# A change to a kernel

A Trainium2 kernel in raw Bass. Each change is traced through the code before it is run; then its result is given, and at the end why.

## The inputs

From the reference program:

~~~python
kernel_name = 'mk_gnn_preln_d4_gnn_r8_b4bd47'
~~~

The reference program's inputs, by name, type and shape:

~~~text
x: float32 [12500, 64]
src: int32 [200000]
dst: int32 [200000]
edge_attr_32: float32 [200000, 32]
edge_type_9: int32 [200000]
L0_gnn_weights: float32 [3, 18, 64, 64]
L0_gnn_biases: float32 [3, 18, 64]
L1_gnn_W: float32 [768, 64]
L1_gnn_b: float32 [64]
L1_gnn_gamma: float32 [64]
L1_gnn_beta: float32 [64]
L3_gnn_We: float32 [64, 32]
L3_gnn_be: float32 [64]
L3_gnn_W1: float32 [64, 64]
L3_gnn_b1: float32 [64]
L3_gnn_W2: float32 [64, 64]
L3_gnn_b2: float32 [64]
~~~

## The kernel

This version passes the check below. Parts that the changes do not touch are left out, as marked.

~~~python
import concourse.bass as bass
from concourse import mybir
from contextlib import ExitStack
FP32 = mybir.dt.float32
BF16 = mybir.dt.bfloat16
FP16 = mybir.dt.float16
I32 = mybir.dt.int32
ALU = mybir.AluOpType
ACT = mybir.ActivationFunctionType
AX = mybir.AxisListType
P = 128
NODES, F, EDGES, EDGE_F, REL = 12500, 64, 200000, 32, 9
NT = -(-NODES // P)
NPAD = NT * P
LAST = NPAD - 1
TILES = 1568
EPAD = TILES * P
GRP = 4
GROUPS = TILES // GRP
# ... lines 20 to 28 stand in the diff
LANE_BITS = 11
DIST_BITS = 5
DST_BLKS = TILES // 32
BLK = 32
BLKS = LANE // BLK
# ... lines 34 to 38 left out
CH = 7
NCH = NT // CH
# ... lines 41 to 45 left out
def wait(eng, s, value):
    if not (isinstance(value, int) and value <= 0):
        eng.wait_ge(s, value)
def at(i, g, par):
    return i + g // par, g % par
def pipeline(eng, par, *stages):
    depth, iters = len(stages) - 1, GROUPS // par
    def body(i, first=False, last=False):
        if first:
            for g in range(depth):
                for j in range(g + 1):
                    stages[j](*at(0, g - j, par))
        for g in range(par):
            for j, stage in enumerate(stages):
                if not (last and g + depth - j >= par):
                    stage(*at(i, g + depth - j, par))
    body(0, first=True)
    with eng.Fori(1, iters - 1) as i:
        body(i)
    body(iters - 1, last=True)
# ... lines 66 to 75 stand in the diff
        return GRP - (g in self.at)
    def landed(self, i, g):
        mine = [h for h in range(g % RING, self.unroll, RING)]
        each = sum(self.columns(h) for h in mine)
        return (i * each + sum(self.columns(h) for h in mine if h <= g)) * 16
    def share(self, i, g, lanes):
        j = next(k for k, last in enumerate(self.at) if last >= g)
        first = self.at[j - 1] + 1 if j else 0
        length = self.at[j] - first + 1
        k, quads = g - first, lanes // 4
        todo = []
        if isinstance(i, int) and i == 0 and j == 0 and k < length - 3:
            todo.append((0, 0, 4 * (k * quads // (length - 3)), 4 * ((k + 1) * quads // (length - 3))))
        if not (isinstance(i, int) and i * self.m + j + 1 == self.n):
# ... lines 90 to 101 stand in the diff
    with eng.Fori(1, NCH // 2) as j:
        for q in range(2):
            one(j, q)
def build(nc, x3, srcL, dstL, dstprev, typeL, attrT, w0, w1, b1r, gam, bet,
          weT, g1T, g1b, g2T, out):
    ctx = ExitStack()
    with ctx:
# ... lines 109 to 114 left out
        def sem(name):
            return ctx.enter_context(nc.semaphore(name))
        def sems(name, n):
            return [sem(f"{name}{i}") for i in range(n)]
        bank = [ctx.enter_context(nc.psum_tensor(f"bank{i}", [P, 512], FP32)) for i in range(8)]
# ... lines 120 to 122 left out
        r3 = nc.dram_tensor("r3", [EPAD, F], FP32).ap()
        dst_blocks, src_blocks = (nc.dram_tensor(f"{o}_blocks", [N_BLK, ROW], FP32).ap() for o in ("dst", "src"))
        XF = sb("X", [P, NT * F])
        X = XF[:, :].rearrange("p (a f) -> p a f", f=F)
        HY = sb("HY", [P, 2 * NT * F])
        H = HY[:, 0:NT * F].rearrange("p (a f) -> p a f", f=F)
# ... lines 129 to 132 left out
            {"row": sb(f"row_{o}", [P, TILES], I32), "gate": sb(f"gate_{o}", [P, TILES], BF16),
             "same": sb(f"same_{o}", [P, 1]), "chain": sb(f"chain_{o}", [P, 1]),
             "first_end": sb(f"first_end_{o}", [P, 1], I32)} for o in ("dst", "src"))
# ... lines 136 to 139 left out
        ident = sb("ident", [P, P])
# ... lines 141 to 153 left out
        end_i = sb("end_i", [P, NT + 2 * CH], I32)
# ... lines 155 to 172 left out
        pool_passed, pe_passed, sp_passed, act_passed = (
            sem("pool_passed"), sem("pe_passed"), sem("sp_passed"), sem("act_passed"))
# ... lines 175 to 178 left out
        with ExitStack() as st:
            def tmp(name, shape, dt=FP32):
                return st.enter_context(nc.sbuf_tensor(unique(name), shape, dt))
# ... lines 182 to 195 left out
                def _(sp):
                    sp.dma_start(src_i, srcL).then_inc(ldi, 16)
                    sp.dma_start(dst_i, dstL).then_inc(ldi, 16)
                    sp.dma_start(type_i, typeL).then_inc(ldi, 16)
                    sp.dma_start(dstprev_i[:, :], dstprev).then_inc(ldi, 16)
# ... lines 201 to 279 left out
                    step(dve.scalar_tensor_tensor(by_dst["row"][:, 0:TILES], ia, float(NT), ib, ALU.mult, ALU.add))
# ... lines 281 to 328 left out
            last = tmp("last", [P, 1], I32)
# ... lines 330 to 334 left out
            def sort_keys(dve):
                n, at, swap_no = [0], [0], [0]
# ... lines 337 to 458 left out
            with nc.Block() as block:
# ... lines 460 to 484 left out
                def _(pool):
                    pool.wait_ge(blocks_out, 16)
                    pool.wait_ge(blocks_found, 1)
                    for m in range(NT):
                        row = dst_rows[0][:, m, :] if m < in_x else dst_rows[1][:, m - in_x, :]
# ... lines 490 to 503 left out
                def _(dve):
# ... lines 505 to 626 left out
                    def count(c):
                        q, nodes = c % 2, slice(c * CH, c * CH + CH)
                        dve.wait_ge(blk_in[q], (c // 2 + 1) * (CH * 16))
                        within(ring[:, q], thr[:, nodes], CH, src_got[:, nodes, :], blk_read)
                    def count_dst(c):
                        w = 2 * CH
                        nodes = slice(c * w, c * w + w)
# ... lines 634 to 651 left out
                    def src_gates():
                        gate, same = by_src["gate"], by_src["same"]
                        ids = run_work.bitcast(I32)
# ... lines 655 to 657 left out
                        step(dve.tensor_single_scalar(by_src["row"][:, 0:TILES], keys, 16383, ALU.bitwise_and))
# ... lines 659 to 745 left out
                def _(pe):
                    for o, (is_lo, is_hi, lanes, nb) in enumerate(((dst_is_lo, dst_is_hi, P, DST_BLKS),
                                                                   (blk_is_lo, blk_is_hi, SRC_LANES, BLKS))):
                        pe.wait_ge(heads_hot, o + 1)
                        for j in range(nb):
                            mm = pe.matmul(bank[3 + 3 * o][:, 0:NT], is_lo[0:lanes, j, :], is_hi[0:lanes, j, :],
# ... lines 752 to 762 left out
        with ExitStack() as st:
            def tmp(name, shape, dt=FP32):
                return st.enter_context(nc.sbuf_tensor(unique(name), shape, dt))
# ... lines 766 to 769 left out
            with nc.Block() as block:
# ... lines 771 to 810 left out
                def _(pe):
                    for o in range(2):
                        for b in range(2):
                            first = 1 if b == 0 else 0
                            sums = C[:, :, o * REL:o * REL + REL]
                            to = bank[2 + 2 * o + b]
                            pe.matmul(to[:, 0:KH].rearrange("p (a r) -> p a r", r=REL), shift[:, :],
                                      sums[:, b * half:b * half + half, :], start=True, stop=False)
                            mm = pe.matmul(to[:, first * REL:KH].rearrange("p (a r) -> p a r", r=REL),
                                           wrap[:, :], sums[:, b * half + first - 1:b * half + half - 1, :],
                                           start=False, stop=True)
                        mm.then_inc(nd_pe, 1)
                @block.scalar
# ... lines 824 to 839 stand in the diff
            parts = (slice(0, NT // 2), slice(NT // 2, NT))
            def wide(c, h):
                return col[c][:, h].unsqueeze(2).broadcast_to([P, NT // 2, F])
            with nc.Block() as block:
# ... lines 844 to 864 left out
                def _(act):
                    for k, h in enumerate(parts):
                        act.wait_ge(v, v0 + 3 * k + 3)
                        act.activation(SQ[:, h, :], H[:, h, :], ACT.Square).then_inc(a, 1)
                    for k, h in enumerate(parts):
                        act.wait_ge(v, v0 + 7 + k)
                        act.activation(col["t1"][:, h], col["t0"][:, h], ACT.Sqrt, bias=eps_c[:, :],
                                       scale=1.0 / F).then_inc(a, 1)
                @block.sync
                def _(sp):
                    if table is not None:
                        tv = table.rearrange("(p a) f -> p a f", p=P)
                        for k, h in enumerate(parts):
                            sp.wait_ge(v, v0 + 10 + 2 * k)
                            sp.dma_start(tv[:, h, :], H[:, h, :]).then_inc(ln_out, 16)
                        tables_out[0] += 1
                        sp.wait_ge(ln_out, tables_out[0] * 2 * 16)
        def relational():
# ... lines 883 to 887 left out
            with ExitStack() as st:
                def tmp(name, shape, dt=FP32):
                    return st.enter_context(nc.sbuf_tensor(unique(name), shape, dt))
# ... lines 891 to 913 left out
                with nc.Block() as block:
# ... lines 915 to 934 left out
                    def _(pe):
                        def transpose(m, k):
# ... lines 937 to 939 left out
                            for q in range(2):
                                mm = pe.matmul(bank[6 + k][:, q * P:q * P + P],
# ... lines 942 to 944 left out
                        def products(m, k):
# ... lines 946 to 948 left out
                            for c in range(3):
                                cols = slice(384 * c, 384 * c + 384)
                                terms = ((ones_b[:, :], b_parts), (hT[:, k, 0, :], w_00), (hT[:, k, 0, :], w_11),
                                         (hT[:, k, 1, :], w_20))
                                for q, (left, right) in enumerate(terms):
                                    mm = pe.matmul(bank[3 * k + c][:, 0:384], left, right[:, cols],
# ... lines 955 to 991 left out
                    def _(dve):
# ... lines 993 to 1006 left out
                        def halve(pair, b, n):
                            lo, width = ((9, 9), (4, 4), (2, 2), (1, 1))[n]
# ... lines 1009 to 1045 left out
        def carry_over(table, width, last, order, with_max=False):
# ... lines 1047 to 1049 left out
            with ExitStack() as st:
                def tmp(name, shape, dt=FP32):
                    return st.enter_context(nc.sbuf_tensor(unique(name), shape, dt))
# ... lines 1053 to 1056 left out
                with nc.Block() as block:
                    @block.tensor
                    def _(pe):
                        for q in range(parts):
                            pe.transpose(bank[0][0:sums, q * P:q * P + P], last[:, q * P:q * P + sums], ident[:, :])
                        for q, gate in enumerate((order["chain"], chain_max)[:parts]):
                            mm = pe.matmul(bank[1][:, q * P:q * P + P], gate[:, :].broadcast_to([P, P]), ident[:, :],
                                           start=True, stop=True)
                        mm.then_inc(up, 1)
                        for q in range(parts):
                            pe.wait_ge(run, before["run"] + q + 2)
                            pe.transpose(bank[2 + q][:, 0:sums], total[0:sums, q, 0:P], ident[0:sums, 0:sums]
                                         ).then_inc(down, 1)
                    @block.scalar
                    def _(act):
                        act.wait_ge(up, before["up"] + 1)
                        act.activation(lasts[0:sums, 0:parts * P], bank[0][0:sums, 0:parts * P], ACT.Copy
                                       ).then_inc(joined, 1)
# ... lines 1075 to 1091 left out
                    def _(pool):
                        at = bass.IndirectOffsetOnAxis(order["first_end"][:, 0:1], 0)
                        pool.indirect_dma_start(ends[:, :], None, table, at, bounds_check=EPAD - 1, oob_is_err=True
                                                ).then_inc(rows_in, 16)
                        pool.wait_ge(fixed, before["fixed"] + parts)
                        pool.indirect_dma_start(table, at, ends[:, :], None, bounds_check=EPAD - 1, oob_is_err=True
                                                ).then_inc(put, 16)
                        pool.wait_ge(put, before["put"] + 16)
# ... lines 1100 to 1102 left out
        gathered = sems("gathered", RING)
        side_f_in, side_turned, side_i_in, side_out, side_in = (
            sem("side_f"), sem("side_turned"), sem("side_i"), sem("side_out"), sem("side_in"))
        side_list = nc.dram_tensor("side_list", [3 * 56, P], I32).ap()
        rows_sp, rows_act = sems("rows_sp", 3), sems("rows_act", 3)
        rows_sp_2, rows_act_2 = sems("rows_sp_2", 3), sems("rows_act_2", 3)
        edge_max, edge_sum, edge_attr = Apart("max", by_dst), Apart("sum", by_src), Apart("attr", by_dst)
        before = {"max": (0, [0] * RING, 0, 0),
                  "sum": (1, [edge_max.landed(edge_max.iters - 1, edge_max.unroll - RING + r) for r in range(RING)],
                          edge_max.m, 0)}
        before["attr"] = (2, [before["sum"][1][r] + edge_sum.landed(edge_sum.iters - 1, edge_sum.unroll - RING + r)
# ... lines 1114 to 1120 stand in the diff
                                apart.order["row"][:, g * GRP + GRP - 1:TILES:apart.unroll * GRP]).then_inc(side_f_in, 1)
        def turn_list(pe, apart, side_f, turn, copies):
            pe.wait_ge(side_f_in, copies + apart.m)
            pe.transpose(bank[7][0:apart.n, 0:P], side_f[:, :], ident[:, :]).then_inc(side_turned, 1)
        def list_ids(act, apart, side_i, turn):
            act.wait_ge(side_turned, turn + 1)
            act.activation(side_i[:, :], bank[7][0:apart.n, 0:P], ACT.Copy).then_inc(side_i_in, 1)
        def keep_list(sp, apart, side_i, ids, turn):
# ... lines 1129 to 1132 left out
            for q, (lo, hi) in enumerate(((0, apart.by_sp), (apart.by_sp, P))):
                sp.dma_start(ids[q:q + 1, 0:apart.n * (hi - lo)].rearrange("o (n w) -> o n w", w=hi - lo),
                             kept[:, lo:hi].unsqueeze(0)).then_inc(side_in, 16)
        def fetch_rows(eng, regs, table, ids, q, apart, i, g, GR, cols, landed):
            lanes, lane_0 = (apart.by_sp, 0) if q == 0 else (apart.by_act, apart.by_sp)
            for number, j, lo, hi in apart.share(i, g, lanes):
                if hi > lo:
# ... lines 1140 to 1147 stand in the diff
            U = apart.unroll
            signed, squares_in, negative = sem("pe_signed"), sem("pe_squares"), sem("pe_negative")
            sum_done, max_done = sem("pe_sum"), sem("pe_max")
            sent = sems("pe_sent", SENT)
            own, banks = slice(0, F), 4
            with ExitStack() as st:
                def tmp(name, shape, dt=FP32):
                    return st.enter_context(nc.sbuf_tensor(unique(name), shape, dt))
                G = tmp("G", [P, RING, GRP, F])
                minus = tmp("minus", [P, P])
                Wo = tmp("Wo", [P, SENT, GRP, 4 * F])
                side_f, side_i, ids, GR = apart_tiles(tmp, apart, F)
# ... lines 1160 to 1162 left out
                with nc.Block() as block:
                    @block.gpsimd
                    def _(pool):
                        for n in range(GROUPS):
                            g, r = n % U, n % RING
                            wait(pool, signed, n - RING + 1)
                            for k in range(apart.columns(g)):
                                t = n * GRP + k
                                pool.indirect_dma_start(
                                    G[:, r, k, :], None, htab[0],
                                    bass.IndirectOffsetOnAxis(by_dst["row"][:, t:t + 1], 0)).then_inc(gathered[r], 16)
                    @block.tensor
                    def _(pe):
# ... lines 1176 to 1178 left out
                        def sign(i, g):
                            n, r, j, k = i * U + g, g % RING, apart.which(g), apart.columns(g)
                            wait(pe, max_done, (n - banks) * GRP + GRP)
                            pe.sem_inc(pe_passed, 1)
                            pe.wait_ge(gathered[r], base[r] + apart.landed(i, g))
                            for h in range(2):
                                x = G[:, r, 2 * h:min(2 * h + 2, k), :].rearrange("p k f -> p (k f)")
                                w = (min(2 * h + 2, k) - 2 * h) * F
                                to = bank[2 * (g % banks) + h]
# ... lines 1188 to 1197 stand in the diff
                    def _(act):
                        list_ids(act, apart, side_i, turn)
                        regs = [act.alloc_register(f"max_act{j}") for j in range(16)]
                        def squares(i, g):
                            n = i * U + g
# ... lines 1203 to 1208 left out
                            wait(act, signed, apart.free(i, g))
                            act.sem_inc(act_passed, 1)
# ... lines 1211 to 1213 left out
                    def _(dve):
                        list_columns(dve, apart, side_f)
                        dve.memset(Wo[:, SENT - 1, GRP - 1, :], 0.0).then_inc(sum_done, 1)
                        dve.tensor_scalar(minus[:, :], ident[:, :], -1.0, None, ALU.mult).then_inc(negative, 1)
                        def two(v):
                            return v.rearrange("p (s f) -> p s f", s=2)
                        def runs(i, g):
# ... lines 1221 to 1223 left out
                            wait(dve, sent[b], (i * (U // SENT) + g // SENT) * 16)
# ... lines 1225 to 1253 left out
        node_rows = sems("node_rows", 4)
        OF_NODES = ("x_new", "means_in", "rooted", "turned", "centered", "normed", "table")
        of_nodes = {s: sem(f"nodes_{s}") for s in OF_NODES}
        def pna_nodes(table):
            RING = 4
            wl, fetched = sem("pn_wl"), node_rows
# ... lines 1260 to 1273 left out
            def nodes(c):
# ... lines 1275 to 1277 left out
            with ExitStack() as st:
                def tmp(name, shape, dt=FP32):
                    return st.enter_context(nc.sbuf_tensor(unique(name), shape, dt))
                R = tmp("R", [P, RING, CH, 4 * F])
                ms = tmp("ms", [P, 2, CH, F])
                aT = tmp("aT", [P, 2, 2, P])
                W = tmp("W", [P, 2, 3 * F])
# ... lines 1285 to 1300 left out
                with nc.Block() as block:
                    @block.sync
                    def _(sp):
                        sp.dma_start(W[:, :, :], w1).then_inc(wl, 16)
                        sp.dma_start(bias[:, :], b1r).then_inc(wl, 16)
                        sp.dma_start(gamma[:, :], gam).then_inc(wl, 16)
                        sp.dma_start(beta[:, :], bet).then_inc(wl, 16)
                        tv = table.rearrange("(p a) f -> p a f", p=P)
                        for k in range(WIDES):
                            sp.wait_ge(normed, k + 1)
                            sp.wait_ge(normed_act, k + 1)
                            sp.dma_start(tv[:, wide(k), :], H[:, wide(k), :]).then_inc(table_in, 16)
                        sp.wait_ge(table_in, WIDES * 16)
                    @block.gpsimd
                    def _(pool):
                        for c in range(NCH):
                            wait(pool, t_done, (c - RING + 1) * CH)
                            for k in range(CH):
                                m = c * CH + k
                                pool.indirect_dma_start(R[:, c % RING, k, :], None, r1,
                                                        bass.IndirectOffsetOnAxis(end_i[:, m:m + 1], 0)
                                                        ).then_inc(fetched[c % RING], 16)
# ... lines 1323 to 1434 left out
                    def _(pe):
# ... lines 1436 to 1445 left out
                        def product(m):
                            pe.wait_ge(aT_done, m + 1)
                            wait(pe, y_read, m - 3)
                            for h in range(2):
                                mm = pe.matmul(bank[y_bank[m % 4]][:, 0:3 * F], aT[:, m % 2, h, :], W[:, h, :],
# ... lines 1451 to 1483 left out
                    def _(act):
# ... lines 1485 to 1527 left out
                        def rows(k):
                            act.wait_ge(turned, k + 1)
                            for a in range(k * WIDE, k * WIDE + BY_ACT):
                                last = act.activation(H[:, a, :], X[:, a, :], ACT.Relu, bias=col["t0"][:, a:a + 1],
# ... lines 1532 to 1538 left out
        def sum_edges():
            apart = edge_sum
            turn, base, copies, _ = before["sum"]
            U = apart.unroll
            sum_done, sent = sem("se_sum"), sems("se_sent", SENT)
            own = slice(0, F)
            with ExitStack() as st:
                def tmp(name, shape, dt=FP32):
                    return st.enter_context(nc.sbuf_tensor(unique(name), shape, dt))
                G = tmp("G", [P, RING, GRP, F])
                Wo = tmp("Wo", [P, SENT, GRP, F])
                side_f, side_i, ids, GR = apart_tiles(tmp, apart, F)
                out_v = r2.rearrange("(p t) f -> p t f", p=P)
                with nc.Block() as block:
                    @block.gpsimd
                    def _(pool):
                        for n in range(GROUPS):
                            g, r = n % U, n % RING
                            wait(pool, sum_done, (n - RING) * GRP + GRP + 1)
                            for k in range(apart.columns(g)):
                                t = n * GRP + k
                                pool.indirect_dma_start(
                                    G[:, r, k, :], None, htab[1],
                                    bass.IndirectOffsetOnAxis(by_src["row"][:, t:t + 1], 0)).then_inc(gathered[r], 16)
                    @block.tensor
                    def _(pe):
                        turn_list(pe, apart, side_f, turn, copies)
                    @block.scalar
                    def _(act):
                        list_ids(act, apart, side_i, turn)
                        regs = [act.alloc_register(f"sum_act{j}") for j in range(32)]
                        act.wait_ge(side_in, turn * 32 + 32)
                        def rows(i, g):
                            wait(act, sum_done, apart.free(i, g) * GRP + 1)
                            act.sem_inc(act_passed, 1)
                            fetch_rows(act, regs, htab[1], ids, 1, apart, i, g, GR, own, rows_act_2)
                        pipeline(act, U, rows)
                    @block.vector
                    def _(dve):
                        list_columns(dve, apart, side_f)
                        dve.memset(Wo[:, SENT - 1, GRP - 1, :], 0.0).then_inc(sum_done, 1)
                        def runs(i, g):
# ... lines 1581 to 1592 stand in the diff
                                                         ALU.mult, ALU.add).then_inc(sum_done, 1)
                        pipeline(dve, U, runs)
                    @block.sync
                    def _(sp):
                        keep_list(sp, apart, side_i, ids, turn)
                        sp.wait_ge(side_in, turn * 32 + 32)
                        regs = [sp.alloc_register(f"sum_sp{j}") for j in range(32)]
                        def store(i, g):
                            n, b = i * U + g, g % SENT
                            sp.wait_ge(sum_done, n * GRP + GRP + 1)
                            sp.sem_inc(sp_passed, 1)
                            sp.dma_start(out_v[:, bass.ds(n * GRP, GRP), :], Wo[:, b, :, :]).then_inc(sent[b], 16)
                            fetch_rows(sp, regs, htab[1], ids, 0, apart, i, g, GR, own, rows_sp_2)
                        pipeline(sp, U, store)
                        for b in range(SENT):
                            sp.wait_ge(sent[b], GROUPS // SENT * 16)
                carry_over(r2, F, Wo[:, SENT - 1, GRP - 1, :], by_src)
        def add_sums(table):
            RING = 4
            fetched = node_rows
            added, means, rooted, turned, centered, normed, table_in = (of_nodes[s] for s in OF_NODES)
            masked, summed, dev_sq, spread_sq = (sem(f"as_{s}") for s in ("masked", "summed", "dev_sq", "spread_sq"))
            base = NCH // 2
            def nodes(c):
# ... lines 1617 to 1619 left out
            with ExitStack() as st:
                def tmp(name, shape, dt=FP32):
                    return st.enter_context(nc.sbuf_tensor(unique(name), shape, dt))
                R = tmp("R", [P, RING, CH, F])
                U = tmp("U", [P, CH, F])
                with nc.Block() as block:
                    @block.gpsimd
                    def _(pool):
                        for c in range(NCH):
                            wait(pool, masked, c - RING + 1)
                            for k in range(CH):
                                m = c * CH + k
                                pool.indirect_dma_start(R[:, c % RING, k, :], None, r2,
                                                        bass.IndirectOffsetOnAxis(out_end_i[:, m:m + 1], 0)
                                                        ).then_inc(fetched[c % RING], 16)
                    @block.vector
                    def _(dve):
                        for c in range(NCH):
# ... lines 1638 to 1657 left out
                            dve.reciprocal(col["rstd"][:, nodes(c)], col["t1"][:, nodes(c)]).then_inc(turned, 1)
# ... lines 1659 to 1662 left out
                    def _(act):
                        for c in range(NCH):
                            act.wait_ge(centered, base + c + 1)
                            act.activation(SQ[:, nodes(c), :], H[:, nodes(c), :], ACT.Square).then_inc(dev_sq, 1)
                            act.wait_ge(spread_sq, c + 1)
                            act.activation(col["t1"][:, nodes(c)], col["t0"][:, nodes(c)], ACT.Sqrt, bias=eps_c[:, :],
                                           scale=1.0 / F).then_inc(rooted, 1)
                    @block.sync
                    def _(sp):
                        tv = table.rearrange("(p a) f -> p a f", p=P)
                        for c in range(NCH):
                            sp.wait_ge(normed, base + c + 1)
                            sp.dma_start(tv[:, nodes(c), :], H[:, nodes(c), :]).then_inc(table_in, 16)
                        sp.wait_ge(table_in, (base + NCH) * 16)
        def gine_edges():
# ... lines 1678 to 1684 stand in the diff
            with ExitStack() as st:
                def tmp(name, shape, dt=FP32):
                    return st.enter_context(nc.sbuf_tensor(unique(name), shape, dt))
                G = tmp("G", [P, RING, GRP, F])
                attr = tmp("attr", [EDGE_F + 1, AHEAD, GRP * P])
# ... lines 1690 to 1693 left out
                side_f, side_i, ids, GR = apart_tiles(tmp, apart, F)
                out_v = r3.rearrange("(p t) f -> p t f", p=P)
                with nc.Block() as block:
                    @block.gpsimd
                    def _(pool):
                        pool.memset(attr[EDGE_F:EDGE_F + 1, :, :], 1.0).then_inc(wl, 1)
                        for n in range(GROUPS):
                            g, r = n % U, n % RING
                            wait(pool, e_done, n - RING + 1)
                            for k in range(apart.columns(g)):
                                t = n * GRP + k
                                pool.indirect_dma_start(
                                    G[:, r, k, :], None, htab[2],
                                    bass.IndirectOffsetOnAxis(by_dst["row"][:, t:t + 1], 0)).then_inc(gathered[r], 16)
                    @block.tensor
                    def _(pe):
                        turn_list(pe, apart, side_f, turn, copies)
                        pe.wait_ge(wl, 17)
                        def embed(i, g):
                            n, b = i * U + g, g % AHEAD
                            wait(pe, x_done, n - AHEAD + 1)
                            pe.wait_ge(attr_in[b], (i * (U // AHEAD) + g // AHEAD) * 16 + 16)
                            pe.matmul(bank[b][:, 0:GRP * F], nil[:, 0:P], nil[:, :], start=True, stop=False)
                            for k in range(GRP):
                                pe.matmul(bank[b][:, k * F:k * F + F], attr[:, b, k * P:k * P + P], We[:, :],
                                          start=False, stop=False)
                            r, j, k = g % RING, apart.which(g), apart.columns(g)
                            pe.wait_ge(gathered[r], base[r] + apart.landed(i, g))
# ... lines 1722 to 1730 stand in the diff
                    @block.scalar
                    def _(act):
                        list_ids(act, apart, side_i, turn)
                        regs = [act.alloc_register(f"attr_act{j}") for j in range(16)]
                        def rows(i, g):
                            if isinstance(i, int) and i == 0 and g == 0:
                                act.wait_ge(side_in, turn * 32 + 32)
                            wait(act, x_done, apart.free(i, g))
                            act.sem_inc(act_passed, 1)
                            fetch_rows(act, regs, htab[2], ids, 1, apart, i, g, GR, own, rows_act)
                        pipeline(act, U, rows)
                    @block.vector
                    def _(dve):
# ... lines 1744 to 1746 left out
                        def message(i, g):
                            n, b = i * U + g, g % 2
                            dve.wait_ge(e_done, n + 1)
                            wait(dve, sum_done, (n - 1) * GRP + 1)
                            dve.tensor_scalar(D[:, b, :, :], bank[g % AHEAD][:, 0:GRP * F].rearrange("p (k f) -> p k f", f=F),
                                              0.0, None, ALU.max).then_inc(x_done, 1)
                        def runs(i, g):
                            n, b, q = i * U + g, g % SENT, g % 2
                            dve.wait_ge(x_done, n + 1)
                            wait(dve, sent[b], (i * (U // SENT) + g // SENT) * 16)
# ... lines 1757 to 1764 left out
                    def _(sp):
                        sp.dma_start(We[:, :], weT).then_inc(wl, 16)
                        keep_list(sp, apart, side_i, ids, turn)
                        sp.wait_ge(wl, 17)
                        regs = [sp.alloc_register(f"attr_sp{j}") for j in range(16)]
                        def load(i, g):
                            n, b = i * U + g, g % AHEAD
                            wait(sp, e_done, n - AHEAD + 1)
# ... lines 1773 to 1776 left out
                        def store(i, g):
                            n, b = i * U + g, g % SENT
                            sp.wait_ge(sum_done, n * GRP + GRP + 1)
                            sp.sem_inc(sp_passed, 1)
                            sp.dma_start(out_v[:, bass.ds(n * GRP, GRP), :], Wo[:, b, :, :]).then_inc(sent[b], 16)
                            if isinstance(i, int) and i == 0 and g == 0:
                                sp.wait_ge(side_in, turn * 32 + 32)
                            fetch_rows(sp, regs, htab[2], ids, 0, apart, i, g, GR, own, rows_sp)
                        pipeline(sp, U, load, nothing, nothing, store)
                        for b in range(SENT):
# ... lines 1787 to 1801 stand in the diff
                W1 = tmp("W1", [F, F])
                W2 = tmp("W2", [F + 1, F])
                b1 = tmp("b1", [F, 1])
                with nc.Block() as block:
                    @block.sync
# ... lines 1807 to 1848 stand in the diff
                        pe.wait_ge(unit_row, 1)
                        def one(j, q):
                            c = j * 2 + q
                            pe.wait_ge(u, c * 2 + 2)
                            for h, (first, count) in enumerate(sets):
                                wait(pe, aT_done, c * 2 + h - 1)
                                pe.sem_inc(pe_passed, 1)
                                for k in range(count):
                                    tr = pe.transpose(bank[h][0:F, k * P:k * P + P], U[:, q, first + k, :],
                                                      ident[:, :])
                                tr.then_inc(t_done, 1)
                            for h, (first, count) in enumerate(sets):
                                pe.wait_ge(aT_done, c * 2 + h + 1)
                                wait(pe, hid_done, c * 2 + h - 1)
                                pe.sem_inc(pe_passed, 1)
                                pe.matmul(bank[2 + h][0:F, 0:count * P], W1[:, :], aT[:, h, 0:count * P],
                                          start=True, stop=True).then_inc(h_done, 1)
                            for h, (first, count) in enumerate(sets):
                                pe.wait_ge(hid_done, c * 2 + h + 1)
                                wait(pe, x_done, c * 2 + h - 1)
                                for k in range(count):
                                    mm = pe.matmul(bank[4 + h][:, k * F:k * F + F], hid[:, h, k * P:k * P + P],
                                                   W2[:, :], start=True, stop=True)
                                mm.then_inc(o_done, 1)
                        chunks(pe, one)
                    @block.scalar
                    def _(act):
                        act.wait_ge(wl, 3 * 16)
                        def one(j, q):
                            c = j * 2 + q
                            for h, (first, count) in enumerate(sets):
                                act.wait_ge(t_done, c * 2 + h + 1)
                                wait(act, h_done, c * 2 + h - 1)
                                act.activation(aT[:, h, 0:count * P], bank[h][0:F, 0:count * P], ACT.Copy
                                               ).then_inc(aT_done, 1)
                            for h, (first, count) in enumerate(sets):
                                act.wait_ge(h_done, c * 2 + h + 1)
                                wait(act, o_done, c * 2 + h - 1)
                                act.activation(hid[0:F, h, 0:count * P], bank[2 + h][0:F, 0:count * P], ACT.Relu,
                                               bias=b1[:, :]).then_inc(hid_done, 1)
                        chunks(act, one)
        relational()
        weights.close()
        norm(1, htab[0])
        pna_edges()
        pna_nodes(htab[1])
        sum_edges()
# ... lines 1896 to 1907 stand in the diff
    import concourse.bacc as bacc
    from concourse.bass_utils import run_bass_kernel_spmd
    def lanes(a, fill):
        a = np.asarray(a)
# ... lines 1912 to 1914 left out
    before = np.concatenate([np.full(1, -1, dst.dtype), dst_flat[TILES - 1:-1:TILES]])
    x_pad = np.concatenate([np.asarray(x), np.zeros((NPAD - NODES, F), np.float32)])
    attr = np.concatenate([np.asarray(edge_attr_32), np.zeros((EPAD - EDGES, EDGE_F), np.float32)])
# ... lines 1918 to 1941 left out
~~~

## The check

Each version is built for the chip and then run in the instruction-level simulator with its race detector on. The run must end, and the outputs must be finite and agree with the reference within bounds. A version can fail by a data race, a semaphore race, a deadlock, NaN or inf, wrong values, a read of memory that it has not written, or a refusal by the build. The simulator fills memory that was never written with NaN and refuses most reads of bytes that still belong to an earlier tile.

## Change 1, to the kernel above

~~~diff
--- before.py
+++ after.py
@@ -20,9 +20,11 @@
 RING = 7
 SENT = 4
 AHEAD = 4
-PASSES = {"max": {"unroll": 28, "at": (8, 18, 27), "by_sp": 60},
-          "sum": {"unroll": 28, "at": (8, 18, 27), "by_sp": 56},
-          "attr": {"unroll": 28, "at": (8, 18, 27), "by_sp": 44}}
+SPECIALS = (7, 15, 23, 31, 39, 47, 55)
+SLOTS = (0, 1, 2, 0, 1, 2, 1)
+PASSES = {"max": {"unroll": 56, "by_sp": 56},
+          "sum": {"unroll": 56, "by_sp": 54},
+          "attr": {"unroll": 56, "by_sp": 48}}
 KEYS = NT * REL
 KH = KEYS // 2
 LANE = 1 << 11
@@ -66,10 +68,11 @@
 class Apart:
     def __init__(self, name, order):
         plan = PASSES[name]
-        self.unroll, self.at, self.by_sp = plan["unroll"], plan["at"], plan["by_sp"]
-        self.order, self.m, self.iters = order, len(plan["at"]), GROUPS // plan["unroll"]
+        self.unroll, self.at, self.by_sp = plan["unroll"], SPECIALS, plan["by_sp"]
+        self.order, self.m, self.iters = order, len(self.at), GROUPS // plan["unroll"]
         self.n = self.m * self.iters
         self.by_act = P - self.by_sp
+        self.slots = max(SLOTS) + 1
     def which(self, g):
         return self.at.index(g) if g in self.at else None
     def columns(self, g):
@@ -90,12 +93,16 @@
             todo.append((i * self.m + j + 1, (j + 1) % self.m,
                          4 * (k * quads // length), 4 * ((k + 1) * quads // length)))
         return todo
+    def slot(self, j):
+        return SLOTS[j]
+    def past(self, i, j, lanes):
+        return (i * SLOTS.count(SLOTS[j]) + SLOTS[:j + 1].count(SLOTS[j])) * (lanes * 16)
     def free(self, i, g):
         j = next(k for k, last in enumerate(self.at) if last >= g)
-        body = i + (j + 1) // self.m - 1
+        body = i if j else i - 1
         if isinstance(body, int) and body < 0:
             return 0
-        return body * self.unroll + self.at[(j + 1) % self.m] + 1
+        return body * self.unroll + self.at[j - 1] + 1
 def chunks(eng, one):
     for q in range(2):
         one(0, q)
@@ -824,16 +831,6 @@
                 def _(act):
                     act.wait_ge(nd, 6)
                     act.activation(col["t0"][:, :], col["deg"][:, :], ACT.Ln, bias=1.0).then_inc(nd_act, 1)
-        def fetch(pool, table, win, R, win_ready, fetched):
-            def one(j, q):
-                pool.wait_ge(win_ready, j * 2 + q + 1)
-                pool.sem_inc(pool_passed, 1)
-                for k in range(CH):
-                    pool.indirect_dma_start(R[:, q, k, :], None, table,
-                                            bass.IndirectOffsetOnAxis(win[:, q, k:k + 1], 0)).then_inc(fetched[q], 16)
-            chunks(pool, one)
-        def window(eng, win, index, j, q, win_ready):
-            eng.tensor_copy(win[:, q, :], index[:, bass.ds((j * 2 + q) * CH, CH)]).then_inc(win_ready, 1)
         def norm(i, table):
             v, a, v0, a0 = ln_v, ln_a, i * ln_steps, i * 4
             n = [v0]
@@ -1114,7 +1111,7 @@
                               for r in range(RING)], edge_max.m + edge_sum.m, 1)
         def apart_tiles(tmp, apart, width):
             return (tmp("side_f", [P, apart.n]), tmp("side_i", [apart.n, P], I32),
-                    tmp("ids", [2, apart.n * max(apart.by_sp, apart.by_act)], I32), tmp("GR", [P, apart.m, width]))
+                    tmp("ids", [2, apart.n * max(apart.by_sp, apart.by_act)], I32), tmp("GR", [P, apart.slots, width]))
         def list_columns(dve, apart, side_f):
             for j, g in enumerate(apart.at):
                 dve.tensor_copy(side_f[:, j::apart.m],
@@ -1140,8 +1137,8 @@
                     eng.load(regs[0:hi - lo], ids[q:q + 1, bass.ds(number * lanes + lo, hi - lo)])
                     for e in range(lo, hi):
                         node = eng.snap(regs[e - lo], min_val=0, max_val=NPAD - 1)
-                        eng.dma_start(GR[lane_0 + e:lane_0 + e + 1, j, cols], table[bass.ds(node, 1), :]
-                                      ).then_inc(landed[j], 16)
+                        eng.dma_start(GR[lane_0 + e:lane_0 + e + 1, apart.slot(j), cols], table[bass.ds(node, 1), :]
+                                      ).then_inc(landed[apart.slot(j)], 16)
         def pna_edges():
             apart = edge_max
             turn, base, copies, _ = before["max"]
@@ -1188,10 +1185,10 @@
                                 pe.matmul(to[:, 0:w], minus[:, :], x, start=True, stop=True)
                                 mm = pe.matmul(to[:, 2 * F:2 * F + w], ident[:, :], x, start=True, stop=True)
                             if j is not None:
-                                pe.wait_ge(rows_sp[j], i * (apart.by_sp * 16) + apart.by_sp * 16)
-                                pe.wait_ge(rows_act[j], i * (apart.by_act * 16) + apart.by_act * 16)
-                                pe.matmul(to[:, F:2 * F], minus[:, :], GR[:, j, :], start=True, stop=True)
-                                mm = pe.matmul(to[:, 3 * F:4 * F], ident[:, :], GR[:, j, :], start=True, stop=True)
+                                pe.wait_ge(rows_sp[apart.slot(j)], apart.past(i, j, apart.by_sp))
+                                pe.wait_ge(rows_act[apart.slot(j)], apart.past(i, j, apart.by_act))
+                                pe.matmul(to[:, F:2 * F], minus[:, :], GR[:, apart.slot(j), :], start=True, stop=True)
+                                mm = pe.matmul(to[:, 3 * F:4 * F], ident[:, :], GR[:, apart.slot(j), :], start=True, stop=True)
                             mm.then_inc(signed, 1)
                         pipeline(pe, U, sign)
                     @block.scalar
@@ -1581,12 +1578,12 @@
                             n, b, r, j = i * U + g, g % SENT, g % RING, apart.which(g)
                             dve.wait_ge(gathered[r], base[r] + apart.landed(i, g))
                             if j is not None:
-                                dve.wait_ge(rows_sp_2[j], i * (apart.by_sp * 16) + apart.by_sp * 16)
-                                dve.wait_ge(rows_act_2[j], i * (apart.by_act * 16) + apart.by_act * 16)
+                                dve.wait_ge(rows_sp_2[apart.slot(j)], apart.past(i, j, apart.by_sp))
+                                dve.wait_ge(rows_act_2[apart.slot(j)], apart.past(i, j, apart.by_act))
                             wait(dve, sent[b], (i * (U // SENT) + g // SENT) * 16)
                             for k in range(GRP):
                                 before_it = Wo[:, b, k - 1, :] if k else Wo[:, (b - 1) % SENT, GRP - 1, :]
-                                row = G[:, r, k, :] if k < apart.columns(g) else GR[:, j, :]
+                                row = G[:, r, k, :] if k < apart.columns(g) else GR[:, apart.slot(j), :]
                                 dve.wait_ge(sum_done, n * GRP + k + 1)
                                 dve.scalar_tensor_tensor(Wo[:, b, k, :], before_it,
                                                          by_src["gate"][:, bass.ds(n * GRP + k, 1)], row,
@@ -1678,7 +1675,8 @@
             apart = edge_attr
             turn, base, copies, used = before["attr"]
             U = apart.unroll
-            past_sp, past_act = (used * edge_max.iters * w * 16 for w in (edge_max.by_sp, edge_max.by_act))
+            past_sp, past_act = ([used * edge_max.iters * SLOTS.count(q) * (w * 16) for q in range(apart.slots)]
+                                 for w in (edge_max.by_sp, edge_max.by_act))
             wl, attr_in, nil_in = sem("ge_wl"), sems("ge_attr", AHEAD), sem("ge_nil")
             e_done, x_done, sum_done, sent = sem("ge_e"), sem("ge_x"), sem("ge_sum"), sems("ge_sent", SENT)
             own = slice(0, F)
@@ -1722,9 +1720,9 @@
                             mm = pe.matmul(bank[b][:, 0:k * F], ident[:, :],
                                            G[:, r, 0:k, :].rearrange("p k f -> p (k f)"), start=False, stop=j is None)
                             if j is not None:
-                                pe.wait_ge(rows_sp[j], past_sp + i * (apart.by_sp * 16) + apart.by_sp * 16)
-                                pe.wait_ge(rows_act[j], past_act + i * (apart.by_act * 16) + apart.by_act * 16)
-                                mm = pe.matmul(bank[b][:, k * F:k * F + F], ident[:, :], GR[:, j, :], start=False, stop=True)
+                                pe.wait_ge(rows_sp[apart.slot(j)], past_sp[apart.slot(j)] + apart.past(i, j, apart.by_sp))
+                                pe.wait_ge(rows_act[apart.slot(j)], past_act[apart.slot(j)] + apart.past(i, j, apart.by_act))
+                                mm = pe.matmul(bank[b][:, k * F:k * F + F], ident[:, :], GR[:, apart.slot(j), :], start=False, stop=True)
                             mm.then_inc(e_done, 1)
                         pe.wait_ge(nil_in, 1)
                         pipeline(pe, U, embed)
@@ -1787,15 +1785,16 @@
                             sp.wait_ge(sent[b], GROUPS // SENT * 16)
                 carry_over(r3, F, Wo[:, SENT - 1, GRP - 1, :], by_dst)
         def gine_nodes():
-            wl, win_ready, fetched, u = sem("gn_wl"), sem("gn_win"), sems("gn_fetched", 2), sem("gn_u")
+            RING = 4
+            wl, fetched, u = sem("gn_wl"), node_rows, sem("gn_u")
             t_done, aT_done, h_done, hid_done, o_done, x_done, unit_row = (
                 sem("gn_t"), sem("gn_aT"), sem("gn_h"), sem("gn_hid"), sem("gn_o"), sem("gn_x"), sem("gn_unit"))
+            stored = sem("stored")
             sets = ((0, 4), (4, 3))
             with ExitStack() as st:
                 def tmp(name, shape, dt=FP32):
                     return st.enter_context(nc.sbuf_tensor(unique(name), shape, dt))
-                win = tmp("win", [P, 2, CH], I32)
-                R = tmp("R", [P, 2, CH, F])
+                R = tmp("R", [P, RING, CH, F])
                 U = tmp("U", [P, 2, CH, F])
                 aT = tmp("aT", [F, 2, 4 * P])
                 hid = tmp("hid", [F + 1, 2, 4 * P])
@@ -1807,42 +1806,45 @@
                     def _(sp):
                         for t, d in ((W1, g1T), (W2, g2T), (b1, g1b)):
                             sp.dma_start(t[:, :], d).then_inc(wl, 16)
+                        for c in range(NCH):
+                            nodes = slice(c * CH, c * CH + CH)
+                            sp.wait_ge(x_done, c * 2 + 2)
+                            sp.dma_start(out[:, nodes, :], X[:, nodes, :]).then_inc(stored, 16)
+                        sp.wait_ge(stored, NCH * 16)
                     @block.gpsimd
                     def _(pool):
-                        fetch(pool, r3, win, R, win_ready, fetched)
+                        for c in range(NCH):
+                            wait(pool, u, (c - RING) * 2 + 1)
+                            for k in range(CH):
+                                m = c * CH + k
+                                pool.indirect_dma_start(R[:, c % RING, k, :], None, r3,
+                                                        bass.IndirectOffsetOnAxis(end_i[:, m:m + 1], 0)
+                                                        ).then_inc(fetched[c % RING], 16)
                     @block.vector
                     def _(dve):
-                        def inputs(j, q):
-                            c = j * 2 + q
-                            nodes = bass.ds(c * CH, CH)
-                            dve.wait_ge(fetched[q], j * (CH * 16) + CH * 16)
+                        def inputs(c):
+                            q, nodes = c % 2, slice(c * CH, c * CH + CH)
+                            earlier = 2 * len(range(c % RING, NCH, RING))
+                            dve.wait_ge(fetched[c % RING], (earlier + c // RING + 1) * (CH * 16))
                             wait(dve, t_done, c * 2 - 2)
-                            dve.tensor_tensor(U[:, q, :, :], R[:, q, :, :],
+                            dve.tensor_tensor(U[:, q, :, :], R[:, c % RING, :, :],
                                               col["has"][:, nodes].unsqueeze(2).broadcast_to([P, CH, F]), ALU.mult
                                               ).then_inc(u, 1)
-                            window(dve, win, end_i, j + 1, q, win_ready)
                             dve.wait_ge(u, c * 2 + 1)
                             dve.tensor_tensor(U[:, q, :, :], U[:, q, :, :], H[:, nodes, :], ALU.add).then_inc(u, 1)
-                        def outputs(j, q):
-                            c = j * 2 + q
+                        def outputs(c):
                             for h, (first, count) in enumerate(sets):
-                                a = bass.ds(c * CH + first, count)
+                                a = slice(c * CH + first, c * CH + first + count)
                                 dve.wait_ge(o_done, c * 2 + h + 1)
                                 dve.tensor_tensor(X[:, a, :], X[:, a, :],
                                                   bank[4 + h][:, 0:count * F].rearrange("p (k f) -> p k f", f=F),
                                                   ALU.add).then_inc(x_done, 1)
-                        for q in range(2):
-                            window(dve, win, end_i, 0, q, win_ready)
                         dve.memset(hid[F:F + 1, :, :], 1.0).then_inc(unit_row, 1)
-                        inputs(0, 0)
-                        inputs(0, 1)
-                        outputs(0, 0)
-                        with dve.Fori(1, NCH // 2) as j:
-                            inputs(j, 0)
-                            outputs(j - 1, 1)
-                            inputs(j, 1)
-                            outputs(j, 0)
-                        outputs(NCH // 2 - 1, 1)
+                        inputs(0)
+                        for c in range(1, NCH):
+                            inputs(c)
+                            outputs(c - 1)
+                        outputs(NCH - 1)
                     @block.tensor
                     def _(pe):
                         pe.wait_ge(wl, 3 * 16)
@@ -1896,12 +1898,6 @@
         add_sums(htab[2])
         gine_edges()
         gine_nodes()
-        stored = sem("stored")
-        with nc.Block() as block:
-            @block.sync
-            def _(sp):
-                sp.dma_start(out, X[:, :, :]).then_inc(stored, 16)
-                sp.wait_ge(stored, 16)
 def kernel(x, src, dst, edge_attr_32, edge_type_9, L0_gnn_weights, L0_gnn_biases, L1_gnn_W, L1_gnn_b,
            L1_gnn_gamma, L1_gnn_beta, L3_gnn_We, L3_gnn_be, L3_gnn_W1, L3_gnn_b1, L3_gnn_W2, L3_gnn_b2):
     import numpy as np
~~~

### Trace

1. The hunks in order.
 - Constants: `unroll` goes from 28 to 56, the specials become (7,15,...,55), `SLOTS` maps seven specials to three GR slots, and `by_sp` becomes 56, 54, 48 (was 60, 56, 44).
 - `Apart`: `slots`, `slot`, `past` and a new `free`.
 - `fetch` and `window` are removed.
 - `apart_tiles`: GR has `apart.slots` columns.
 - `fetch_rows`: destination and semaphore are indexed by slot.
 - Max, sum and attr readers wait for `past(...)` on rows_sp/rows_act (or the `_2` pair) and read GR by slot; `past_sp` and `past_act` become lists.
 - `gine_nodes`: R has four slots, gathers index `end_i` directly, `node_rows` is reused, and the output is stored per chunk.
 - The final store block is removed.

2. Shapes. GROUPS = 1568/4 = 392, so iters = 392/56 = 7, m = 7, n = 49. `side_f[:, j::7]` has 7 columns, and `row[:, g*4+3:1568:224]` also gives 7. `side_list` holds 3*56 rows, and 49 fit in each 56-row part. `bank[7][0:49, 0:P]` is legal. U is a multiple of RING = 7 and of SENT = 4, so g % RING stays consistent from body to body.

3. Space. ids is 49*72*4 = 14112 B in max (was 42*68*4 = 11424), 49*74*4 = 14504 B in sum (was 12096), and 49*80*4 = 15680 B in attr (was 14112). GR keeps three columns. In `gine_nodes`, R grows by 2*7*64*4 = 3584 B. Growth is small and the full total cannot be formed from the printed lines.

4. Can a slot be overwritten before its reader is done? During the interval ending at special j, `share` issues special j+1. `free` gives i*56 + at[j-1] + 1 for j > 0 and (i-1)*56 + 56 = i*56 for j = 0, so special j-1 has been consumed. The slot sequence is 0,1,2,0,1,2,1 and then 0,1,2 again. The shortest reuse distance is 2: special 4 to 6, and 6 to the next body's 1. Special 6 is fetched in interval j = 5, after special 4 is freed. The next special 1 is fetched in interval j = 0, after the previous body's special 6. Both close on `return body * self.unroll + self.at[j - 1] + 1`.

5. Do the waits on a shared slot count correctly? For slot 1 in body i, `past` gives (3i+1), (3i+2), (3i+3) times lanes*16 for j = 1, 4, 6. A later fetch into the slot starts only after the earlier one is read, so no early increments mix in. The formula assumes that each special brings exactly `lanes` increments of 16. That must be tested against `share`.

6. How many rows does `share` issue? It computes `quads = lanes // 4`, and the bounds are `4 * (k * quads // length)` to `4 * ((k + 1) * quads // length)`. The last k gives 4*quads. The start-up portion, with `length - 3` = 5 steps, also ends at 4*quads. The count therefore equals lanes only when lanes is a multiple of 4.
 - max: 56 and 72, quads 14 and 18, giving 56 and 72. Exact.
 - attr: 48 and 80, quads 12 and 20, giving 48 and 80. Exact.
 - sum: 54 and 74, quads 13 and 18, giving 52 and 72. Two rows are missing on each queue.
 The old values 60/68, 56/72 and 44/84 are all multiples of 4, so this is new.

7. What does the short count do in `sum_edges`? At i = 0, g = 7, j = 0, DVE waits for `rows_sp_2[0]` >= past(0,0,54) = 1*54*16 = 864. SP's fetches of number 0 add 52*16 = 832. Could another fetch into slot 0 supply the remaining 32? The next user is j = 3, number 3, issued in interval j = 2, groups 16 to 23. SP's `store(0, 16)` first waits for `sum_done` >= 16*4+4+1 = 69. DVE stands before the sums of group 7, so `sum_done` is at most 1 + 7*4 = 29. SP is even held at store(0,7), which needs 33. The `rows_act_2[0]` wait likewise needs 74*16 = 1184 and gets 72*16 = 1152; Activation's number 3 needs `free` = at[1]+1 = 16 groups, so `sum_done` >= 65. Nobody can make up the difference. The `_2` semaphores are used only by this pass, so no residue fills them either. This is a permanent stall.

8. Does anything earlier stop the run? In the max pass, special 0 at group 7 is fetched at groups 0 to 4 and special 1 at groups 0 to 7. PE at group 7 needs SP to have stored group 4, which depends only on groups up to 4. With 16 registers, the largest piece is 4*ceil(18/5) = 16 rows. In sum, Activation's largest piece is also 16, under 32; in attr, 20/5 = 4 quads gives 16. `landed` uses `columns`: the specials are 0 to 6 modulo 7 in turn, so each ring slot loses one column per body, consistently between pool and readers.

9. `past_sp` for attr: used = 1, 7*SLOTS.count(q)*56*16, i.e. 14, 21 and 14 fetches. That matches the max totals per slot, which are exact there.

10. `gine_nodes`. NCH = 14. Slots 0 and 1 get 4 chunks and slots 2 and 3 get 3 in each of the two earlier passes, which matches `2 * len(range(c % RING, NCH, RING))`. The pool's wait for u >= (c-4)*2+1 covers the multiply that reads R of chunk c-4. U is guarded by `t_done` >= c*2-2. The store waits for `x_done` >= c*2+2, both halves of chunk c. The removed `window` and `fetch` have no user left in the printed lines. These places close, though they come after the stall.

11. Weighing. The row count in sum is certain on every schedule: 832 is offered against 864. Nothing before it in the printed lines races, reads unwritten data or breaks a hardware rule. Rows 52, 53, 126 and 127 of GR would also stay unwritten, but DVE never passes the wait to read them. The forecast is a hang in `sum_edges` at the first special group.

Verdict before the run: it deadlocks (chance of passing: 3 in 100).

### Result

The version deadlocked.

~~~text
DeadlockException: Deadlock detected!
simulate(): machine quiescent with 5 timeline(s) still parked — deadlock:
  Core 0: SP waits for DVE, DVE waits for SP.
  The program has branches, so an instruction said to be still to come may never run.
  Core 0: SP is stuck at I-60796 (EventSemaphore, just before kernel.py:1601): se_sum (Sem216) is 29 and must be >= 33. DVE I-56684 (TensorScalarPtr, kernel.py:1588) would add 1, but comes 2 instructions after I-56682, where DVE is stuck; 643 more instructions would add to it.
  Core 0: DVE is stuck at I-56682 (EventSemaphore, just before kernel.py:1588): rows_sp_20 (Sem161) is 832 and must be >= 864. SP I-61261 (DMACopy, kernel.py:1140) would add 16, but comes 151 instructions after I-60796, where SP is stuck; 259 more instructions would add to it.
  Core 0: PL is stuck at I-40320 (RegisterMove, just before kernel.py:1557): se_sum (Sem216) is 29 and must be >= 33. DVE I-56684 (TensorScalarPtr, kernel.py:1588) would add 1, but comes 2 instructions after I-56682, where DVE is stuck; 643 more instructions would add to it.
  Core 0: PE is stuck at I-69334 (EventSemaphore, just before kernel.py:1058): barrier_Pool_Activation_PE_DVE_SP_release (Sem97) is 0 and must be >= 1. PL I-69341 (EventSemaphore, just before kernel.py:1091) would add 4, but comes 2931 instructions after I-40320, where PL is stuck; 5 more instructions would add to it.
  ... the rest is left out
~~~

## Trying a fix

Steps 6 and 7 found it: DVE waits in `sum_edges` for `rows_sp_20` >= 864 and has 832, with `se_sum` at 29. The repair must make both shares multiples of 4. Changing `by_sp` to 56 gives 56/72; max and attr already comply.

~~~diff
--- before.py
+++ after.py
@@ -24,5 +24,5 @@
 SLOTS = (0, 1, 2, 0, 1, 2, 1)
 PASSES = {"max": {"unroll": 56, "by_sp": 56},
-          "sum": {"unroll": 56, "by_sp": 54},
+          "sum": {"unroll": 56, "by_sp": 56},
           "attr": {"unroll": 56, "by_sp": 48}}
 KEYS = NT * REL
~~~

Sum now offers 56*16 = 896 and 72*16 = 1152 increments, exactly what its two waits demand, and writes all 128 lanes of the slot. `ids` shrinks from 14504 to 14112 bytes per partition, and the largest piece is 16 rows against 32 registers. The remaining risk lies in the attr pass and `gine_nodes`, which the stalled run never reached; their printed counts and slot reuse close. Chance of passing: 91 in 100.

The patched version passed the check.

The pass confirms that a 56/72 split closes the stall and that the attr pass and `gine_nodes` complete with it; the patched version was not run on a chip. It cures the fault, giving up only the 54/74 split. "The repair must make both shares multiples of 4" is too strong: `share`, with its `quads = lanes // 4`, could instead issue the leftover rows. That was not tried.

## Why change 1 failed

`share` issues whole quads, 4*(lanes // 4) rows per queue, while `past` counts every lane as `lanes * 16`. The two agree only when both `by_sp` and `P - by_sp` are multiples of 4. Before the change no printed line enforced this; the chosen splits 60/68, 56/72 and 44/84 happened to satisfy it.

A chip would be harmed too (not run): the missing increments come from no instruction that can still be reached, and the Trainium skill's page "Debugging Trainium Hangs" lists unsatisfiable semaphore waits as a cause of hangs.

The trace in hindsight. The forecast was right. Steps 6 and 7 decided it, and the message prints the SP and DVE values that step 7 derived.

The first run reached `sum_edges`, so step 8's doubt about a stall in the max pass is settled for the simulator; that step rested partly on left-out Activation and `squares` lines. The Activation shortfall in step 7 is not printed in the message, though the arithmetic holds. The counts of steps 9 and 10 concern parts that the first run never reached; the patched version ran through them and passed. Step 3 formed no full space total, but both versions built.

To carry over. When a split such as `by_sp` is retuned, check that both parts suit the rounding in the code that issues the work (here multiples of 4), because the wait counts every lane while the issue loop counts whole quads.
